# A change to a kernel

A Trainium2 kernel in Tile for eight cores. Each change is traced through the code before it is run; then its result is given, and at the end why.

## The inputs

From the reference program:

~~~python
kernel_name = 'mk_xattn_seq_d1_seqx_r2_14386f'
~~~

The reference program's inputs, by name, type and shape, before any split over the cores:

~~~text
x: bfloat16 [16, 256, 512]
ctx_512: bfloat16 [16, 256, 256]
fside_BxSxS_0: bfloat16 [16, 256, 256]
L0_xattn_a_ln1_g: bfloat16 [512]
L0_xattn_a_ln1_b: bfloat16 [512]
L0_xattn_a_ln2_g: bfloat16 [256]
L0_xattn_a_ln2_b: bfloat16 [256]
L0_xattn_a_Wq: bfloat16 [512, 512]
L0_xattn_a_bq: bfloat16 [512]
L0_xattn_a_Wk: bfloat16 [256, 512]
L0_xattn_a_bk: bfloat16 [512]
L0_xattn_a_Wv: bfloat16 [256, 512]
L0_xattn_a_bv: bfloat16 [512]
L0_xattn_a_Wo: bfloat16 [512, 512]
L0_xattn_a_bo: bfloat16 [512]
L0_xattn_v_ln1_g: bfloat16 [512]
L0_xattn_v_ln1_b: bfloat16 [512]
L0_xattn_v_ln2_g: bfloat16 [256]
L0_xattn_v_ln2_b: bfloat16 [256]
L0_xattn_v_Wq: bfloat16 [512, 512]
L0_xattn_v_bq: bfloat16 [512]
L0_xattn_v_Wk: bfloat16 [256, 512]
L0_xattn_v_bk: bfloat16 [512]
L0_xattn_v_Wv: bfloat16 [256, 512]
L0_xattn_v_bv: bfloat16 [512]
L0_xattn_v_Wo: bfloat16 [512, 512]
L0_xattn_v_bo: bfloat16 [512]
L0_xattn_ln_g: bfloat16 [512]
L0_xattn_ln_b: bfloat16 [512]
L0_xattn_fc_W: bfloat16 [512, 512]
L0_xattn_fc_b: bfloat16 [512]
~~~

## The kernel

This version passes the check below.

~~~python
from concourse import mybir
from concourse.libnrt import PhysicalAddress, get_dma_mask_from_physical, logical_to_physical_core_id
from concourse.masks import make_identity
F32 = mybir.dt.float32
BF = mybir.dt.bfloat16
ALU = mybir.AluOpType
ACTF = mybir.ActivationFunctionType
AX = mybir.AxisListType
ENG = mybir.EngineType
GROUPS = [list(range(8))]
EPS = 1e-5
SCALE = 512 ** -0.5
P = 128
QUART = ("core_a", "core_b")
ALL = ("core_a", "core_b", "hbm")
ARMS = 128
def input_shard_spec():
    spec = {
        "x": (ALL, None, None),
        "ctx_512": (ALL, None, None),
        "fside_BxSxS_0": (ALL, None, None),
    }
    for m in "av":
        n = f"L0_xattn_{m}_"
        spec[n + "Wq"] = (QUART, None)
        spec[n + "ln1_g"] = (QUART,)
        spec[n + "ln1_b"] = (QUART,)
        spec[n + "Wk"] = ("hbm", None)
        spec[n + "Wv"] = ("hbm", None)
        spec[n + "ln2_g"] = ("hbm",)
        spec[n + "ln2_b"] = ("hbm",)
        spec[n + "Wo"] = (None, QUART)
        spec[n + "bo"] = (QUART,)
    return spec
def route_to_rank0(arm):
    rank = arm.logical % 8
    phys0 = logical_to_physical_core_id(arm.logical - rank, arm.node_id_4, trn_type="TRN2")
    pa = PhysicalAddress.from_phys(phys0)
    return rank, pa, get_dma_mask_from_physical(arm.pa.phys, phys0)
ORDER = """
W Twq0 Twk0 eq0 Twq1 ek0 Twk1 eq1 A0 xs0 ek1 xs1 A1 vA_t Twv0 vA_e xr0 pe u ev0 xn0 Twv1 ue
B0 ev1 xn1 pw zs00 Tx0 Tx1 xe0 B1 pwe xe1 vB_t zs01 sendA vB_e zr0 pBe y zn00 zn01 Tz00 ye
ze00 Tz01 ze01 pc_ pce sendB rg t00 tA00 tD00 t01 vF_t vF_e xs2 xs3 fr fcs tA01 tD01 xr1
zs10 S0 fre S1 mx0 mx1 ex0 ccr xn2 cr ex1 pn0 Tx2 xn3 T0 cre zs11 Tx3 xe2 Oi0 pn1 xe3 Te0
zr1 T1 zn10 zn11 C0 Te1 Ce0 t10 tA10 tD10 O0 C1 Ce1 t11 tA11 tD11 os0 Oi1 or0 O1 on0 Tz10
os1 Tz11 ze10 or1 ze11 S2 V0 on1 S3 Ve0 mx2 V1 F0 Ve1 R0 mx3 ex2 F1 R1 pn2 ex3 T2 Te2 Oi2 C2
pn3 Ce2 T3 Te3 O2 C3 os2 Ce3 or2 Oi3 O3 on2 os3 V2 Ve2 or3 F2 on3 V3 R2 Ve3 F3 R3
""".split()
def kernel(tc, ins, outs):
    nc = tc.nc
    out = outs[0]
    PE, ACT, DVE, POOL = nc.tensor, nc.scalar, nc.vector, nc.gpsimd
    w = lambda m, n: ins[f"L0_xattn_{'av'[m]}_{n}"]
    with (
        tc.sbuf_pool(name="const", bufs=1) as cp,
        tc.sbuf_pool(name="work", bufs=4) as wk,
        tc.psum_pool(name="tp", bufs=2) as ptp,
        tc.psum_pool(name="po", bufs=3) as ppo,
        tc.psum_pool(name="pc", bufs=1) as ppc,
        tc.psum_pool(name="sc", bufs=2) as psc,
    ):
        nc.scalar.preload_act_table_set("natural_log_exp_and_others")
        allA = cp.tile([P, 8, 262], BF, name="allA")
        allB = cp.tile([P, 8, 258], BF, name="allB")
        payA = cp.tile([P, 262], BF, name="payA")
        payB = cp.tile([P, 258], BF, name="payB")
        recv = [cp.tile([P, 7, 512], BF, name=f"recv{t}") for t in range(4)]
        wq = [cp.tile([P, 512], BF, name=f"wq{m}") for m in range(2)]
        wkk = [cp.tile([P, 512], BF, name=f"wk{m}") for m in range(2)]
        wv = [cp.tile([P, 512], BF, name=f"wv{m}") for m in range(2)]
        wo = [cp.tile([P, 4, P], BF, name=f"wo{m}") for m in range(2)]
        fcw = cp.tile([P, 4, 512], BF, name="fcw")
        xt = [cp.tile([P, 512], BF, name=f"xt{t}") for t in range(4)]
        zt = [[cp.tile([P, 2, 256], BF, name=f"zt{b}{m}") for m in range(2)] for b in range(2)]
        xf = ins["x"].rearrange("b (t p) d -> p (b t) d", p=P)
        zf = [ins[n].rearrange("b (t p) d -> p (b t) d", p=P) for n in ("ctx_512", "fside_BxSxS_0")]
        fcv = ins["L0_xattn_fc_W"].rearrange("(c p) n -> p c n", p=P)
        def load_z(b):
            for m in range(2):
                nc.sync.dma_start(zt[b][m][:], zf[m][:, 2 * b:2 * b + 2, :])
        def load_x(b):
            for t in (2 * b, 2 * b + 1):
                nc.sync.dma_start(xt[t][:], xf[:, t, :])
        for m in range(2):
            nc.sync.dma_start(wq[m][:], w(m, "Wq")[:, :])
            nc.scalar.dma_start(wkk[m][:], w(m, "Wk")[:, :])
        load_x(0)
        load_z(0)
        for m in range(2):
            nc.sync.dma_start(wv[m][:], w(m, "Wv")[:, :])
            nc.sync.dma_start(wo[m][:], w(m, "Wo").rearrange("(c p) n -> p c n", p=P))
        load_x(1)
        load_z(1)
        for h in range(2):
            nc.sync.dma_start(fcw[:, 2 * h:2 * h + 2, :], fcv[:, 2 * h:2 * h + 2, :])
        ident = cp.tile([P, P], BF, name="ident")
        make_identity(nc, ident[:])
        warm = cp.tile([P, 512], BF, name="warm")
        DVE.memset(warm[:], 0.0)
        eps = cp.tile([P, 1], F32, name="eps")
        DVE.memset(eps[:], EPS)
        ones = cp.tile([1, P], BF, name="ones")
        DVE.memset(ones[:], 1.0)
        vec, span, col, colb = {}, {}, {}, {}
        groups = {
            "A": [(f"{nm}{m}", w(m, key), rows) for nm, key, rows in
                  (("bq", "bq", 4), ("b1", "ln1_b", 1), ("g1", "ln1_g", 1)) for m in range(2)],
            "B": [(f"{nm}{m}", w(m, key), rows) for nm, key, rows in
                  (("b2", "ln2_b", 1), ("bv", "bv", 4), ("bo", "bo", 1)) for m in range(2)],
            "F": [("lng", ins["L0_xattn_ln_g"], 4), ("lnb", ins["L0_xattn_ln_b"], 4)],
        }
        for tag, items in groups.items():
            v = vec[tag] = cp.tile([16, P], BF, name="vec" + tag)
            n = 0
            span[tag] = []
            for nm, src, rows in items:
                POOL.dma_start(v[n:n + rows, :], src[:].rearrange("(c p) -> c p", p=P))
                span[tag].append((nm, n, rows))
                n += rows
            if tag == "A":
                for m in range(2):
                    POOL.dma_start(payA[:, 260 + m:261 + m], w(m, "ln2_g")[:].unsqueeze(1))
        fcb = cp.tile([1, 512], BF, name="fcb")
        POOL.dma_start(fcb[:], ins["L0_xattn_fc_b"][:].unsqueeze(0))
        T = {}
        step = {}
        def stage(name):
            def keep(f):
                step[name] = f
            return keep
        def evac(eng, dst, src):
            if eng is ACT:
                eng.copy(dst, src)
            else:
                eng.tensor_copy(dst, src)
        def transposes(key, blocks):
            pt = T[key] = ptp.tile([P, 512], BF, name="ptp")
            for c, blk in enumerate(blocks):
                PE.transpose(pt[:, c * P:(c + 1) * P], blk, ident[:])
        blocks = lambda t: [t[:, c * P:(c + 1) * P] for c in range(4)]
        flat = lambda t: t[:].rearrange("p a b -> p (a b)")
        @stage("W")
        def _():
            pw = psc.tile([P, 2, 256], F32, name="psc")
            for _ in range(7):
                PE.matmul(pw[:].rearrange("p a b -> p (a b)"), warm[:, 0:P], warm[:], start=True, stop=True)
        wqT = [cp.tile([P, 512], BF, name=f"wqT{m}") for m in range(2)]
        wkT = [cp.tile([P, 512], BF, name=f"wkT{m}") for m in range(2)]
        wvT = [cp.tile([P, 512], BF, name=f"wvT{m}") for m in range(2)]
        xT = [cp.tile([P, 4, 256], BF, name=f"xT{b}") for b in range(2)]
        zn = [[cp.tile([P, 2, 256], BF, name=f"zn{b}{m}") for m in range(2)] for b in range(2)]
        zT = [[cp.tile([P, 2, 256], BF, name=f"zT{b}{m}") for m in range(2)] for b in range(2)]
        tT = [[cp.tile([P, 2, 256], BF, name=f"tT{b}{m}") for m in range(2)] for b in range(2)]
        for m in range(2):
            step[f"Twq{m}"] = lambda m=m: transposes(f"wq{m}", blocks(wq[m]))
            step[f"eq{m}"] = lambda m=m: ACT.copy(wqT[m][:], T[f"wq{m}"][:])
            step[f"Twk{m}"] = lambda m=m: transposes(f"wk{m}", blocks(wkk[m]))
            step[f"ek{m}"] = lambda m=m: DVE.tensor_copy(wkT[m][:], T[f"wk{m}"][:])
            step[f"Twv{m}"] = lambda m=m: transposes(f"wv{m}", blocks(wv[m]))
            step[f"ev{m}"] = lambda m=m: ACT.copy(wvT[m][:], T[f"wv{m}"][:])
        def vec_transpose(tag):
            n = span[tag][-1][1] + span[tag][-1][2]
            T["v" + tag] = ptp.tile([P, 512], BF, name="ptp")
            PE.transpose(T["v" + tag][:, :n], vec[tag][:n, :], ident[:n, :n])
        def vec_evac(tag):
            n = span[tag][-1][1] + span[tag][-1][2]
            vc = cp.tile([P, n], F32, name="vc" + tag)
            vcb = cp.tile([P, n], BF, name="vcb" + tag)
            DVE.tensor_copy(vc[:], T["v" + tag][:, :n])
            DVE.tensor_copy(vcb[:], T["v" + tag][:, :n])
            for nm, r, rows in span[tag]:
                col[nm], colb[nm] = vc[:, r:r + rows], vcb[:, r:r + rows]
        for tag in "ABF":
            step[f"v{tag}_t"] = lambda tag=tag: vec_transpose(tag)
            step[f"v{tag}_e"] = lambda tag=tag: vec_evac(tag)
        def project(key, wt, nm):
            pu = T[key] = ppc.tile([P, 512], F32, name="pc")
            for m in range(2):
                for c in range(4):
                    PE.matmul(pu[:, m * 4 + c:m * 4 + c + 1], wt[m][:, c * P:(c + 1) * P],
                              colb[f"{nm}{m}"], start=True, stop=True)
        def project_evac(key, nm, scale):
            u = T[key + "s"] = cp.tile([P, 8], BF, name=key + "s")
            for m in range(2):
                DVE.scalar_tensor_tensor(u[:, m * 4:m * 4 + 4], col[f"{nm}{m}"], scale,
                                         T[key][:, m * 4:m * 4 + 4], op0=ALU.mult, op1=ALU.add)
        def fold_a(m):
            if m == 0:
                T["pA"] = ppo.tile([P, 512], F32, name="po")
            for c in range(4):
                PE.matmul(T["pA"][:, m * P:(m + 1) * P], wqT[m][:, c * P:(c + 1) * P],
                          wkT[m][:, c * P:(c + 1) * P], start=c == 0, stop=c == 3)
        step["A0"], step["A1"] = lambda: fold_a(0), lambda: fold_a(1)
        step["u"] = lambda: project("u", wq, "b1")
        step["ue"] = lambda: project_evac("u", "bq", 0.25)
        @stage("pw")
        def _():
            for m in range(2):
                for c in range(4):
                    PE.matmul(T["u"][:, 8 + m:9 + m], wkT[m][:, c * P:(c + 1) * P],
                              T["us"][:, m * 4 + c:m * 4 + c + 1], start=c == 0, stop=c == 3)
        @stage("pe")
        def _():
            for m in range(2):
                DVE.tensor_scalar(payA[:, m * P:(m + 1) * P], T["pA"][:, m * P:(m + 1) * P],
                                  col[f"g1{m}"], None, op0=ALU.mult)
        @stage("pwe")
        def _():
            DVE.tensor_copy(payA[:, 256:258], T["u"][:, 8:10])
            DVE.tensor_sub(payA[:, 258:260], T["u"][:, 8:10], payA[:, 256:258])
        step["y"] = lambda: project("y", wv, "b2")
        step["ye"] = lambda: project_evac("y", "bv", 0.5)
        def fold_b(m):
            if m == 0:
                T["pB"] = ppo.tile([P, 512], F32, name="po")
            for c in range(4):
                PE.matmul(T["pB"][:, m * P:(m + 1) * P], wvT[m][:, c * P:(c + 1) * P],
                          wo[m][:, c, :], start=c == 0, stop=c == 3)
        step["B0"], step["B1"] = lambda: fold_b(0), lambda: fold_b(1)
        @stage("pc_")
        def _():
            for m in range(2):
                for c in range(4):
                    PE.matmul(T["y"][:, 8:9], wo[m][:, c, :], T["ys"][:, m * 4 + c:m * 4 + c + 1],
                              start=m + c == 0, stop=m + c == 4)
        @stage("pBe")
        def _():
            g2c = cp.tile([P, 2], F32, name="g2c")
            DVE.tensor_copy(g2c[:], payA[:, 260:262])
            for m in range(2):
                DVE.tensor_scalar(payB[:, m * P:(m + 1) * P], T["pB"][:, m * P:(m + 1) * P],
                                  g2c[:, m:m + 1], None, op0=ALU.mult)
        @stage("pce")
        def _():
            bo2 = cp.tile([P, 1], F32, name="bo2")
            DVE.tensor_add(bo2[:], col["bo0"], col["bo1"])
            ccl = cp.tile([P, 1], F32, name="ccl")
            DVE.scalar_tensor_tensor(ccl[:], bo2[:], 0.5, T["y"][:, 8:9], op0=ALU.mult, op1=ALU.add)
            DVE.tensor_copy(payB[:, 256:257], ccl[:])
            DVE.tensor_sub(payB[:, 257:258], ccl[:], payB[:, 256:257])
        def stats(src, mv):
            st = wk.tile([P, 6], F32, name="st", bufs=8)
            DVE.bn_stats(st[:], src)
            DVE.bn_aggr(mv, st[:])
        def rstd(dst, var):
            ACT.activation(dst, var, ACTF.Ln, bias=eps[:])
            ACT.activation(dst, dst, ACTF.Exp, scale=-0.5)
        def normalise(eng, dst, src, mv, rs):
            eng.tensor_scalar(dst, src, mv[:, 0:1], rs, op0=ALU.subtract, op1=ALU.mult)
        mvx = [cp.tile([P, 2, 2], F32, name=f"mvx{b}") for b in range(2)]
        rsx = [cp.tile([P, 2], F32, name=f"rsx{b}") for b in range(2)]
        mvz = [cp.tile([P, 4, 2], F32, name=f"mvz{b}") for b in range(2)]
        rsz = [cp.tile([P, 4], F32, name=f"rsz{b}") for b in range(2)]
        def x_norm(t):
            b, k = divmod(t, 2)
            xh = T[f"xh{t}"] = wk.tile([P, 512], BF, name="xh")
            normalise(DVE, xh[:], xt[t][:], mvx[b][:, k, :], rsx[b][:, k:k + 1])
        for t in range(4):
            b, k = divmod(t, 2)
            step[f"xs{t}"] = lambda t=t, b=b, k=k: stats(xt[t][:], mvx[b][:, k, :])
            step[f"xn{t}"] = lambda t=t: x_norm(t)
            step[f"Tx{t}"] = lambda t=t: transposes(f"x{t}", blocks(T[f"xh{t}"]))
            step[f"xe{t}"] = lambda t=t, b=b, k=k: ACT.copy(
                xT[b][:, :, k * P:(k + 1) * P], T[f"x{t}"][:].rearrange("p (c q) -> p c q", c=4))
        def z_stats(b, m):
            for k in range(2):
                stats(zt[b][m][:, k, :], mvz[b][:, 2 * m + k, :])
        def z_norm(b, m):
            for k in range(2):
                i = 2 * m + k
                normalise(DVE if b == 0 else POOL, zn[b][m][:, k, :], zt[b][m][:, k, :],
                          mvz[b][:, i, :], rsz[b][:, i:i + 1])
        for b in range(2):
            step[f"xr{b}"] = lambda b=b: rstd(rsx[b][:], mvx[b][:, :, 1])
            step[f"zr{b}"] = lambda b=b: rstd(rsz[b][:], mvz[b][:, :, 1])
            for m in range(2):
                step[f"zs{b}{m}"] = lambda b=b, m=m: z_stats(b, m)
                step[f"zn{b}{m}"] = lambda b=b, m=m: z_norm(b, m)
                step[f"Tz{b}{m}"] = lambda b=b, m=m: transposes(
                    f"z{b}{m}", [zn[b][m][:, k, d * P:(d + 1) * P] for d in range(2) for k in range(2)])
                step[f"ze{b}{m}"] = lambda b=b, m=m: ACT.copy(flat(zT[b][m]), T[f"z{b}{m}"][:])
        rg = cp.tile([P, 2, 2], F32, name="rg")
        g2f = cp.tile([P, 2, 2], F32, name="g2f")
        @stage("rg")
        def _():
            hl = cp.tile([P, 2, 4], F32, name="hl")
            DVE.tensor_reduce(
                hl[:], allA[:, :, 256:260].rearrange("p (i j) m -> p j m i", j=2), axis=AX.X, op=ALU.add)
            DVE.tensor_copy(g2f[:], allA[:, 0:2, 260:262])
            DVE.tensor_add(rg[:], hl[:, :, 0:2], hl[:, :, 2:4])
            DVE.tensor_mul(rg[:], rg[:], g2f[:])
        def t_mm(b, m):
            pt = T[f"t{b}{m}"] = ppo.tile([P, 512], F32, name="po")
            for j in range(2):
                for c in range(4):
                    PE.matmul(pt[:, j * 256:(j + 1) * 256], allA[:, 2 * c + j, m * P:(m + 1) * P],
                              xT[b][:, c, :], start=c == 0, stop=c == 3)
        for b in range(2):
            for m in range(2):
                step[f"t{b}{m}"] = lambda b=b, m=m: t_mm(b, m)
                step[f"tA{b}{m}"] = lambda b=b, m=m: ACT.activation(
                    tT[b][m][:, 0, :], T[f"t{b}{m}"][:, 0:256], ACTF.Identity,
                    bias=rg[:, 0, m:m + 1], scale=g2f[:, 0, m:m + 1])
                step[f"tD{b}{m}"] = lambda b=b, m=m: DVE.tensor_scalar(
                    tT[b][m][:, 1, :], T[f"t{b}{m}"][:, 256:512], g2f[:, 1, m:m + 1],
                    rg[:, 1, m:m + 1], op0=ALU.mult, op1=ALU.add)
        fcs = cp.tile([P, 4, 512], BF, name="fcs")
        frow = cp.tile([1, 512], BF, name="frow")
        crow = cp.tile([1, 512], BF, name="crow")
        @stage("fcs")
        def _():
            for c in range(4):
                POOL.tensor_scalar(fcs[:, c, :], fcw[:, c, :], col["lng"][:, c:c + 1], None, op0=ALU.mult)
        @stage("fr")
        def _():
            pF = T["fr"] = ppc.tile([P, 512], F32, name="pc")
            for c in range(4):
                PE.matmul(pF[0:1, :], colb["lnb"][:, c:c + 1], fcw[:, c, :], start=c == 0, stop=False)
            PE.matmul(pF[0:1, :], ones[:, 0:1], fcb[:], start=False, stop=True)
        step["fre"] = lambda: ACT.copy(frow[:], T["fr"][0:1, :])
        @stage("ccr")
        def _():
            ccf = cp.tile([P, 4], F32, name="ccf")
            DVE.tensor_reduce(
                ccf[:], allB[:, :, 256:258].rearrange("p (i j) h -> p i j h", j=2), axis=AX.XY, op=ALU.add)
            ccb = T["ccb"] = cp.tile([P, 4], BF, name="ccb")
            DVE.tensor_copy(ccb[:], ccf[:])
        @stage("cr")
        def _():
            pR = T["cr"] = ppc.tile([P, 512], F32, name="pc")
            for c in range(4):
                PE.matmul(pR[0:1, c * P:(c + 1) * P], T["ccb"][:, c:c + 1], ident[:], start=True, stop=True)
        step["cre"] = lambda: ACT.copy(crow[:], T["cr"][0:1, :])
        Bv = allB[:, :, 0:256].rearrange("p (i j) (m c) -> p j m i c", j=2, m=2)
        def S(t):
            b, k = divmod(t, 2)
            ps = T[f"S{t}"] = psc.tile([P, 2, 256], F32, name="psc")
            for m in range(2):
                for j in range(2):
                    PE.matmul(ps[:, m, :], tT[b][m][:, j, k * P:(k + 1) * P], zT[b][m][:, j, :],
                              start=j == 0, stop=j == 1)
        def row_max(t):
            mx = wk.tile([P, 2], F32, name="mx")
            DVE.reduce_max(mx[:].unsqueeze(2), T[f"S{t}"][:], axis=AX.X)
            nb = T[f"nb{t}"] = wk.tile([P, 2], F32, name="nb")
            DVE.tensor_scalar(nb[:], mx[:], -SCALE, None, op0=ALU.mult)
        def exps(t):
            pr = T[f"pr{t}"] = wk.tile([P, 2, 256], BF, name="pr")
            ls = T[f"ls{t}"] = wk.tile([P, 2], F32, name="ls")
            for m in range(2):
                ACT.activation(pr[:, m, :], T[f"S{t}"][:, m, :], ACTF.Exp, bias=T[f"nb{t}"][:, m:m + 1],
                               scale=SCALE, accum_out=ls[:, m:m + 1])
        def p_norm(t):
            rl = wk.tile([P, 2], F32, name="rl")
            DVE.reciprocal(rl[:], T[f"ls{t}"][:])
            pn = T[f"pn{t}"] = wk.tile([P, 2, 256], BF, name="pn")
            for m in range(2):
                DVE.tensor_scalar(pn[:, m, :], T[f"pr{t}"][:, m, :], rl[:, m:m + 1], None, op0=ALU.mult)
        def p_evac(t):
            pT = T[f"pT{t}"] = wk.tile([P, 4, P], BF, name="pT")
            DVE.tensor_copy(flat(pT), T[f"p{t}"][:])
        def ctx(t):
            b = t // 2
            pc = T[f"C{t}"] = ppc.tile([P, 512], F32, name="pc")
            for m in range(2):
                for d in range(2):
                    for k in range(2):
                        PE.matmul(pc[:, (2 * m + d) * P:(2 * m + d + 1) * P],
                                  zn[b][m][:, k, d * P:(d + 1) * P], T[f"pT{t}"][:, 2 * m + k, :],
                                  start=k == 0, stop=k == 1)
        def ctx_evac(t):
            cT = T[f"cT{t}"] = wk.tile([P, 4, P], BF, name="cT")
            ACT.copy(flat(cT), T[f"C{t}"][:])
        def o_init(t):
            po = T[f"o{t}"] = ppo.tile([P, 512], F32, name="po")
            PE.matmul(po[:], ident[:], xt[t][:], start=True, stop=False)
            PE.matmul(po[:], ones[:], crow[:], start=False, stop=False)
        def o_mm(t):
            for m in range(2):
                for d in range(2):
                    PE.matmul(T[f"o{t}"][:].rearrange("p (i c) -> p i c", i=4), T[f"cT{t}"][:, 2 * m + d, :],
                              Bv[:, d, m], start=False, stop=m + d == 2)
        def o_stats(t):
            T[f"mv{t}"] = wk.tile([P, 2], F32, name="mvo")
            stats(T[f"o{t}"][:], T[f"mv{t}"][:])
        def o_rstd(t):
            T[f"rs{t}"] = wk.tile([P, 1], F32, name="rso")
            rstd(T[f"rs{t}"][:], T[f"mv{t}"][:, 1:2])
        def o_norm(t):
            oh = T[f"oh{t}"] = wk.tile([P, 512], BF, name="oh")
            normalise(DVE, oh[:], T[f"o{t}"][:], T[f"mv{t}"], T[f"rs{t}"][:])
        def oT_evac(t):
            oT = T[f"oT{t}"] = wk.tile([P, 4, P], BF, name="oT")
            ACT.copy(flat(oT), T[f"v{t}"][:])
        def fc(t):
            po = T[f"o{t}"]
            PE.matmul(po[:], ones[:], frow[:], start=False, stop=False, skip_group_check=True)
            for c in range(4):
                PE.matmul(po[:], T[f"oT{t}"][:, c, :], fcs[:, c, :], start=False, stop=c == 3,
                          skip_group_check=True)
        of = out.rearrange("(r b) (t p) d -> p (b t) r d", b=2, p=P)
        coll = tc.collective(replica_groups=GROUPS, sems=6,
                             shared_outs=[allA[:], allB[:]] + [r[:] for r in recv])
        def result(t):
            res = wk.tile([P, 512], BF, name="res")
            ACT.copy(res[:], T[f"o{t}"][:])
            for arm in tc.SwitchCoreId([ENG.Pool, ENG.SP], n=ARMS):
                rank, pa, mask = route_to_rank0(arm)
                if rank:
                    cc.remote_dma(recv[t][:, rank - 1, :], res[:], remote_sem=cc.sems[2 + t],
                                  pid=pa.pnc, routing_id=pa.rid, dma_engine_mask=mask)
                else:
                    masks = [get_dma_mask_from_physical(
                        logical_to_physical_core_id(arm.logical + r, arm.node_id_4, trn_type="TRN2"),
                        arm.pa.phys) for r in range(1, 8)]
                    nc.sync.dma_start(of[:, t, 0], res[:])
                    cc.wait_inc(cc.sems[2 + t], sum(k.bit_count() for k in masks), acquire=[recv[t][:]])
                    nc.sync.dma_start(of[:, t, 1:8], recv[t][:])
        for t in range(4):
            for nm, f in (("S", S), ("mx", row_max), ("ex", exps), ("pn", p_norm), ("Te", p_evac), ("C", ctx),
                          ("Ce", ctx_evac), ("Oi", o_init), ("O", o_mm), ("os", o_stats), ("or", o_rstd),
                          ("on", o_norm), ("Ve", oT_evac), ("F", fc), ("R", result)):
                step[f"{nm}{t}"] = lambda f=f, t=t: f(t)
            step[f"T{t}"] = lambda t=t: transposes(
                f"p{t}", [T[f"pn{t}"][:, m, k * P:(k + 1) * P] for m in range(2) for k in range(2)])
            step[f"V{t}"] = lambda t=t: transposes(f"v{t}", blocks(T[f"oh{t}"]))
        def send(pay, every, s):
            inc = cc.remote_dma_broadcast_einops(every[:], pay[:], remote_sem=cc.sems[s],
                                                 repeat="R p f -> S p R f")
            return lambda: cc.wait_inc(cc.sems[s], inc, acquire=[every[:]])
        with coll as cc, tc.manual_schedule(engines={ENG.PE, ENG.Activation, ENG.DVE}):
            for name in ORDER:
                if name == "sendA":
                    T["waitA"] = send(payA, allA, 0)
                elif name == "sendB":
                    waitB = send(payB, allB, 1)
                    T["waitA"]()
                    waitB()
                else:
                    step[name]()
~~~

## The check

Each version is built for the chip and then run in the instruction-level simulator with its race detector on. The run must end, and the outputs must be finite and agree with the reference within bounds. A version can fail by a data race, a semaphore race, a deadlock, NaN or inf, wrong values, a read of memory that it has not written, or a refusal by the build. The simulator fills memory that was never written with NaN and refuses most reads of bytes that still belong to an earlier tile. Tile gives a tile its slot at its first write; tiles of one tag take their slots in the order in which the code first writes them, while other ready work may be reordered; a deadlock over slots is found when the kernel is built. The race detector takes semaphore waits and drains, with what follows from them, as order. Queue order serves between TensorE's matmuls and transposes, except in the row-tile case below; on another engine it does not order a compute instruction's write after an earlier compute instruction's read, whatever the distance. It also counts as data races, when nothing orders them, two engines on one PSUM bank and 32-partition quadrant, reads included; two matmuls from different row tiles of one tiling mode into one bank and quadrant; and two Pool instructions in which different Q7 cores both read or both write the same 16 partitions, the cores being counted from each operand's start partition. A wait on an engine's compute instruction covers its earlier compute instructions. Most reads of SBUF or PSUM bytes last written under another tensor's name are refused, padding included.

## Change 1, to the kernel above

~~~diff
--- before.py
+++ after.py
@@ -38,17 +38,21 @@
     pa = PhysicalAddress.from_phys(phys0)
     return rank, pa, get_dma_mask_from_physical(arm.pa.phys, phys0)
 ORDER = """
-W Twq0 Twk0 eq0 Twq1 ek0 Twk1 eq1 A0 xs0 ek1 xs1 A1 vA_t Twv0 vA_e xr0 pe u ev0 xn0 Twv1 ue
-B0 ev1 xn1 pw zs00 Tx0 Tx1 xe0 B1 pwe xe1 vB_t zs01 sendA vB_e zr0 pBe y zn00 zn01 Tz00 ye
-ze00 Tz01 ze01 pc_ pce sendB rg t00 tA00 tD00 t01 vF_t vF_e xs2 xs3 fr fcs tA01 tD01 xr1
-zs10 S0 fre S1 mx0 mx1 ex0 ccr xn2 cr ex1 pn0 Tx2 xn3 T0 cre zs11 Tx3 xe2 Oi0 pn1 xe3 Te0
-zr1 T1 zn10 zn11 C0 Te1 Ce0 t10 tA10 tD10 O0 C1 Ce1 t11 tA11 tD11 os0 Oi1 or0 O1 on0 Tz10
-os1 Tz11 ze10 or1 ze11 S2 V0 on1 S3 Ve0 mx2 V1 F0 Ve1 R0 mx3 ex2 F1 R1 pn2 ex3 T2 Te2 Oi2 C2
-pn3 Ce2 T3 Te3 O2 C3 os2 Ce3 or2 Oi3 O3 on2 os3 V2 Ve2 or3 F2 on3 V3 R2 Ve3 F3 R3
+W Twk0 Twk1 ek0:D ek1:D Twq0 xs0 Twq1 eq0:A xs1 eq1:A A0 vA_t A1 vA_e Twv0 xr0 zs01 u pe:A
+xn1:P Twv1 ev0:A ue zs00 pw ev1:A B0 xn0:A B1 pwe Tx1 xs2 sendA zr0 Tx0 xe1:A pBe:D zn00:A
+vB_t xe0:D vB_e xs3 y zn01:A Tz00 ye vF_t t01 rg ze00:A vF_e xr1 zs10 pc_ tA01:A Tz01 xn3:P
+t00 pce xn2:A tD01:D ze01:A zs11 Tx2 sendB tA00:A fr tD00:D zr1 xe2:D zn10:A S0 fre:D S1 mx0
+zn11:A Tx3 Tz10 mx1 cm ex0 xe3:D ze10:D ccr t11 ex1 cme:D pn0 fs2:P cr pn1 tD11:A Tz11 fs3:D
+T0 cre:A t10 tA11:D Te0:A xc0:D xc2:P ze11:A xc3:D C0 tD10:A tA10:D T1 Ce0:A S3 fs0:P Te1:A
+O0 mx3 ex3 xc1:P C1 ob0:D S2 Ce1:A os0 fs1:P V0 O1 Ve0:A of0:D pn3 or0 mx2 T3 ob1:D F0 ex2
+Te3:D of1:D V1 pn2 C3 Ve1:A R0 T2 Ce3:A F1 os1 Te2:D or1 O3 R1 C2 ob3:A os3 Ce2:A of3:P V3
+or3 Ve3:D O2 Fa3 ob2:D Fb3 Ra3 V2 os2 Ve2:A of2:D or2 F2 Rb3 R2
 """.split()
+WAVES = {"0": (0, 0, 512), "1": (1, 0, 512), "2": (2, 0, 512), "a3": (3, 0, 256), "b3": (3, 256, 256)}
 def kernel(tc, ins, outs):
     nc = tc.nc
     out = outs[0]
+    ENGINES = {"A": nc.scalar, "D": nc.vector, "P": nc.gpsimd}
     PE, ACT, DVE, POOL = nc.tensor, nc.scalar, nc.vector, nc.gpsimd
     w = lambda m, n: ins[f"L0_xattn_{'av'[m]}_{n}"]
     with (
@@ -64,7 +68,7 @@
         allB = cp.tile([P, 8, 258], BF, name="allB")
         payA = cp.tile([P, 262], BF, name="payA")
         payB = cp.tile([P, 258], BF, name="payB")
-        recv = [cp.tile([P, 7, 512], BF, name=f"recv{t}") for t in range(4)]
+        recv = {w: cp.tile([P, 7, WAVES[w][2]], BF, name="recv" + w) for w in WAVES}
         wq = [cp.tile([P, 512], BF, name=f"wq{m}") for m in range(2)]
         wkk = [cp.tile([P, 512], BF, name=f"wk{m}") for m in range(2)]
         wv = [cp.tile([P, 512], BF, name=f"wv{m}") for m in range(2)]
@@ -84,6 +88,9 @@
         for m in range(2):
             nc.sync.dma_start(wq[m][:], w(m, "Wq")[:, :])
             nc.scalar.dma_start(wkk[m][:], w(m, "Wk")[:, :])
+        vecA = cp.tile([16, P], BF, name="vecA")
+        for m in range(2):
+            nc.scalar.dma_start(vecA[4 * m:4 * m + 4, :], w(m, "bq")[:].rearrange("(c p) -> c p", p=P))
         load_x(0)
         load_z(0)
         for m in range(2):
@@ -110,11 +117,12 @@
             "F": [("lng", ins["L0_xattn_ln_g"], 4), ("lnb", ins["L0_xattn_ln_b"], 4)],
         }
         for tag, items in groups.items():
-            v = vec[tag] = cp.tile([16, P], BF, name="vec" + tag)
+            v = vec[tag] = vecA if tag == "A" else cp.tile([16, P], BF, name="vec" + tag)
             n = 0
             span[tag] = []
             for nm, src, rows in items:
-                POOL.dma_start(v[n:n + rows, :], src[:].rearrange("(c p) -> c p", p=P))
+                if not nm.startswith("bq"):
+                    POOL.dma_start(v[n:n + rows, :], src[:].rearrange("(c p) -> c p", p=P))
                 span[tag].append((nm, n, rows))
                 n += rows
             if tag == "A":
@@ -128,6 +136,11 @@
             def keep(f):
                 step[name] = f
             return keep
+        def scaled(eng, dst, src, scale):
+            if eng is ACT:
+                ACT.activation(dst, src, ACTF.Identity, scale=scale)
+            else:
+                DVE.tensor_scalar(dst, src, scale, None, op0=ALU.mult)
         def evac(eng, dst, src):
             if eng is ACT:
                 eng.copy(dst, src)
@@ -153,11 +166,11 @@
         tT = [[cp.tile([P, 2, 256], BF, name=f"tT{b}{m}") for m in range(2)] for b in range(2)]
         for m in range(2):
             step[f"Twq{m}"] = lambda m=m: transposes(f"wq{m}", blocks(wq[m]))
-            step[f"eq{m}"] = lambda m=m: ACT.copy(wqT[m][:], T[f"wq{m}"][:])
+            step[f"eq{m}"] = lambda e, m=m: evac(e, wqT[m][:], T[f"wq{m}"][:])
             step[f"Twk{m}"] = lambda m=m: transposes(f"wk{m}", blocks(wkk[m]))
-            step[f"ek{m}"] = lambda m=m: DVE.tensor_copy(wkT[m][:], T[f"wk{m}"][:])
+            step[f"ek{m}"] = lambda e, m=m: evac(e, wkT[m][:], T[f"wk{m}"][:])
             step[f"Twv{m}"] = lambda m=m: transposes(f"wv{m}", blocks(wv[m]))
-            step[f"ev{m}"] = lambda m=m: ACT.copy(wvT[m][:], T[f"wv{m}"][:])
+            step[f"ev{m}"] = lambda e, m=m: evac(e, wvT[m][:], T[f"wv{m}"][:])
         def vec_transpose(tag):
             n = span[tag][-1][1] + span[tag][-1][2]
             T["v" + tag] = ptp.tile([P, 512], BF, name="ptp")
@@ -200,10 +213,9 @@
                     PE.matmul(T["u"][:, 8 + m:9 + m], wkT[m][:, c * P:(c + 1) * P],
                               T["us"][:, m * 4 + c:m * 4 + c + 1], start=c == 0, stop=c == 3)
         @stage("pe")
-        def _():
-            for m in range(2):
-                DVE.tensor_scalar(payA[:, m * P:(m + 1) * P], T["pA"][:, m * P:(m + 1) * P],
-                                  col[f"g1{m}"], None, op0=ALU.mult)
+        def _(e):
+            for m in range(2):
+                scaled(e, payA[:, m * P:(m + 1) * P], T["pA"][:, m * P:(m + 1) * P], col[f"g1{m}"])
         @stage("pwe")
         def _():
             DVE.tensor_copy(payA[:, 256:258], T["u"][:, 8:10])
@@ -224,12 +236,11 @@
                     PE.matmul(T["y"][:, 8:9], wo[m][:, c, :], T["ys"][:, m * 4 + c:m * 4 + c + 1],
                               start=m + c == 0, stop=m + c == 4)
         @stage("pBe")
-        def _():
+        def _(e):
             g2c = cp.tile([P, 2], F32, name="g2c")
             DVE.tensor_copy(g2c[:], payA[:, 260:262])
             for m in range(2):
-                DVE.tensor_scalar(payB[:, m * P:(m + 1) * P], T["pB"][:, m * P:(m + 1) * P],
-                                  g2c[:, m:m + 1], None, op0=ALU.mult)
+                scaled(e, payB[:, m * P:(m + 1) * P], T["pB"][:, m * P:(m + 1) * P], g2c[:, m:m + 1])
         @stage("pce")
         def _():
             bo2 = cp.tile([P, 1], F32, name="bo2")
@@ -246,39 +257,47 @@
             ACT.activation(dst, var, ACTF.Ln, bias=eps[:])
             ACT.activation(dst, dst, ACTF.Exp, scale=-0.5)
         def normalise(eng, dst, src, mv, rs):
-            eng.tensor_scalar(dst, src, mv[:, 0:1], rs, op0=ALU.subtract, op1=ALU.mult)
+            if eng is ACT:
+                nb = wk.tile([P, 1], F32, name="nbias", bufs=8)
+                DVE.scalar_tensor_tensor(nb[:], mv[:, 0:1], -1.0, rs, op0=ALU.mult, op1=ALU.mult)
+                ACT.activation(dst, src, ACTF.Identity, bias=nb[:], scale=rs)
+            else:
+                eng.tensor_scalar(dst, src, mv[:, 0:1], rs, op0=ALU.subtract, op1=ALU.mult)
         mvx = [cp.tile([P, 2, 2], F32, name=f"mvx{b}") for b in range(2)]
         rsx = [cp.tile([P, 2], F32, name=f"rsx{b}") for b in range(2)]
         mvz = [cp.tile([P, 4, 2], F32, name=f"mvz{b}") for b in range(2)]
         rsz = [cp.tile([P, 4], F32, name=f"rsz{b}") for b in range(2)]
-        def x_norm(t):
+        def x_norm(e, t):
             b, k = divmod(t, 2)
             xh = T[f"xh{t}"] = wk.tile([P, 512], BF, name="xh")
-            normalise(DVE, xh[:], xt[t][:], mvx[b][:, k, :], rsx[b][:, k:k + 1])
+            normalise(e, xh[:], xt[t][:], mvx[b][:, k, :], rsx[b][:, k:k + 1])
         for t in range(4):
             b, k = divmod(t, 2)
             step[f"xs{t}"] = lambda t=t, b=b, k=k: stats(xt[t][:], mvx[b][:, k, :])
-            step[f"xn{t}"] = lambda t=t: x_norm(t)
+            step[f"xn{t}"] = lambda e, t=t: x_norm(e, t)
             step[f"Tx{t}"] = lambda t=t: transposes(f"x{t}", blocks(T[f"xh{t}"]))
-            step[f"xe{t}"] = lambda t=t, b=b, k=k: ACT.copy(
-                xT[b][:, :, k * P:(k + 1) * P], T[f"x{t}"][:].rearrange("p (c q) -> p c q", c=4))
+            step[f"xe{t}"] = lambda e, t=t, b=b, k=k: evac(
+                e, xT[b][:, :, k * P:(k + 1) * P], T[f"x{t}"][:].rearrange("p (c q) -> p c q", c=4))
         def z_stats(b, m):
+            st = [wk.tile([P, 6], F32, name="st", bufs=8) for _ in range(2)]
             for k in range(2):
-                stats(zt[b][m][:, k, :], mvz[b][:, 2 * m + k, :])
-        def z_norm(b, m):
+                DVE.bn_stats(st[k][:], zt[b][m][:, k, :])
+            for k in range(2):
+                DVE.bn_aggr(mvz[b][:, 2 * m + k, :], st[k][:])
+        def z_norm(e, b, m):
             for k in range(2):
                 i = 2 * m + k
-                normalise(DVE if b == 0 else POOL, zn[b][m][:, k, :], zt[b][m][:, k, :],
+                normalise(e, zn[b][m][:, k, :], zt[b][m][:, k, :],
                           mvz[b][:, i, :], rsz[b][:, i:i + 1])
         for b in range(2):
             step[f"xr{b}"] = lambda b=b: rstd(rsx[b][:], mvx[b][:, :, 1])
             step[f"zr{b}"] = lambda b=b: rstd(rsz[b][:], mvz[b][:, :, 1])
             for m in range(2):
                 step[f"zs{b}{m}"] = lambda b=b, m=m: z_stats(b, m)
-                step[f"zn{b}{m}"] = lambda b=b, m=m: z_norm(b, m)
+                step[f"zn{b}{m}"] = lambda e, b=b, m=m: z_norm(e, b, m)
                 step[f"Tz{b}{m}"] = lambda b=b, m=m: transposes(
                     f"z{b}{m}", [zn[b][m][:, k, d * P:(d + 1) * P] for d in range(2) for k in range(2)])
-                step[f"ze{b}{m}"] = lambda b=b, m=m: ACT.copy(flat(zT[b][m]), T[f"z{b}{m}"][:])
+                step[f"ze{b}{m}"] = lambda e, b=b, m=m: evac(e, flat(zT[b][m]), T[f"z{b}{m}"][:])
         rg = cp.tile([P, 2, 2], F32, name="rg")
         g2f = cp.tile([P, 2, 2], F32, name="g2f")
         @stage("rg")
@@ -286,7 +305,7 @@
             hl = cp.tile([P, 2, 4], F32, name="hl")
             DVE.tensor_reduce(
                 hl[:], allA[:, :, 256:260].rearrange("p (i j) m -> p j m i", j=2), axis=AX.X, op=ALU.add)
-            DVE.tensor_copy(g2f[:], allA[:, 0:2, 260:262])
+            DVE.tensor_scalar(g2f[:], allA[:, 0:2, 260:262], SCALE, None, op0=ALU.mult)
             DVE.tensor_add(rg[:], hl[:, :, 0:2], hl[:, :, 2:4])
             DVE.tensor_mul(rg[:], rg[:], g2f[:])
         def t_mm(b, m):
@@ -295,29 +314,41 @@
                 for c in range(4):
                     PE.matmul(pt[:, j * 256:(j + 1) * 256], allA[:, 2 * c + j, m * P:(m + 1) * P],
                               xT[b][:, c, :], start=c == 0, stop=c == 3)
+        def t_evac(e, b, m, j):
+            dst, src = tT[b][m][:, j, :], T[f"t{b}{m}"][:, j * 256:(j + 1) * 256]
+            g, r = g2f[:, j, m:m + 1], rg[:, j, m:m + 1]
+            if e is ACT:
+                ACT.activation(dst, src, ACTF.Identity, bias=r, scale=g)
+            else:
+                DVE.tensor_scalar(dst, src, g, r, op0=ALU.mult, op1=ALU.add)
         for b in range(2):
             for m in range(2):
                 step[f"t{b}{m}"] = lambda b=b, m=m: t_mm(b, m)
-                step[f"tA{b}{m}"] = lambda b=b, m=m: ACT.activation(
-                    tT[b][m][:, 0, :], T[f"t{b}{m}"][:, 0:256], ACTF.Identity,
-                    bias=rg[:, 0, m:m + 1], scale=g2f[:, 0, m:m + 1])
-                step[f"tD{b}{m}"] = lambda b=b, m=m: DVE.tensor_scalar(
-                    tT[b][m][:, 1, :], T[f"t{b}{m}"][:, 256:512], g2f[:, 1, m:m + 1],
-                    rg[:, 1, m:m + 1], op0=ALU.mult, op1=ALU.add)
+                step[f"tA{b}{m}"] = lambda e, b=b, m=m: t_evac(e, b, m, 0)
+                step[f"tD{b}{m}"] = lambda e, b=b, m=m: t_evac(e, b, m, 1)
         fcs = cp.tile([P, 4, 512], BF, name="fcs")
-        frow = cp.tile([1, 512], BF, name="frow")
-        crow = cp.tile([1, 512], BF, name="crow")
-        @stage("fcs")
-        def _():
-            for c in range(4):
-                POOL.tensor_scalar(fcs[:, c, :], fcw[:, c, :], col["lng"][:, c:c + 1], None, op0=ALU.mult)
+        fmean = cp.tile([P, 512], F32, name="fmean")
+        frow = cp.tile([P, 512], BF, name="frow")
+        crow = cp.tile([P, 512], BF, name="crow")
+        rows = lambda c: c.broadcast_to([P, P])
+        @stage("cm")
+        def _():
+            pM = T["cm"] = ppc.tile([P, 512], F32, name="pc")
+            for c in range(4):
+                PE.matmul(pM[:], rows(colb["lng"][:, c:c + 1]), fcw[:, c, :], start=c == 0, stop=c == 3)
+        step["cme"] = lambda e: scaled(e, fmean[:], T["cm"][:], 1.0 / 512)
+        def fc_scale(e, c):
+            e.scalar_tensor_tensor(fcs[:, c, :], fcw[:, c, :], col["lng"][:, c:c + 1], fmean[:],
+                                   op0=ALU.mult, op1=ALU.subtract)
+        for c in range(4):
+            step[f"fs{c}"] = lambda e, c=c: fc_scale(e, c)
         @stage("fr")
         def _():
             pF = T["fr"] = ppc.tile([P, 512], F32, name="pc")
             for c in range(4):
-                PE.matmul(pF[0:1, :], colb["lnb"][:, c:c + 1], fcw[:, c, :], start=c == 0, stop=False)
-            PE.matmul(pF[0:1, :], ones[:, 0:1], fcb[:], start=False, stop=True)
-        step["fre"] = lambda: ACT.copy(frow[:], T["fr"][0:1, :])
+                PE.matmul(pF[:], rows(colb["lnb"][:, c:c + 1]), fcw[:, c, :], start=c == 0, stop=False)
+            PE.matmul(pF[:], ones[:], fcb[:], start=False, stop=True)
+        step["fre"] = lambda e: evac(e, frow[:], T["fr"][:])
         @stage("ccr")
         def _():
             ccf = cp.tile([P, 4], F32, name="ccf")
@@ -329,8 +360,11 @@
         def _():
             pR = T["cr"] = ppc.tile([P, 512], F32, name="pc")
             for c in range(4):
-                PE.matmul(pR[0:1, c * P:(c + 1) * P], T["ccb"][:, c:c + 1], ident[:], start=True, stop=True)
-        step["cre"] = lambda: ACT.copy(crow[:], T["cr"][0:1, :])
+                PE.matmul(pR[:, c * P:(c + 1) * P], rows(T["ccb"][:, c:c + 1]), ident[:], start=True, stop=True)
+        step["cre"] = lambda e: evac(e, crow[:], T["cr"][:])
+        xc = [cp.tile([P, 512], BF, name=f"xc{t}") for t in range(4)]
+        for t in range(4):
+            step[f"xc{t}"] = lambda e, t=t: e.tensor_add(xc[t][:], xt[t][:], crow[:])
         Bv = allB[:, :, 0:256].rearrange("p (i j) (m c) -> p j m i c", j=2, m=2)
         def S(t):
             b, k = divmod(t, 2)
@@ -340,25 +374,22 @@
                     PE.matmul(ps[:, m, :], tT[b][m][:, j, k * P:(k + 1) * P], zT[b][m][:, j, :],
                               start=j == 0, stop=j == 1)
         def row_max(t):
-            mx = wk.tile([P, 2], F32, name="mx")
-            DVE.reduce_max(mx[:].unsqueeze(2), T[f"S{t}"][:], axis=AX.X)
             nb = T[f"nb{t}"] = wk.tile([P, 2], F32, name="nb")
-            DVE.tensor_scalar(nb[:], mx[:], -SCALE, None, op0=ALU.mult)
+            DVE.reduce_max(nb[:].unsqueeze(2), T[f"S{t}"][:], axis=AX.X, negate=True)
         def exps(t):
             pr = T[f"pr{t}"] = wk.tile([P, 2, 256], BF, name="pr")
             ls = T[f"ls{t}"] = wk.tile([P, 2], F32, name="ls")
             for m in range(2):
                 ACT.activation(pr[:, m, :], T[f"S{t}"][:, m, :], ACTF.Exp, bias=T[f"nb{t}"][:, m:m + 1],
-                               scale=SCALE, accum_out=ls[:, m:m + 1])
+                               accum_out=ls[:, m:m + 1])
         def p_norm(t):
-            rl = wk.tile([P, 2], F32, name="rl")
-            DVE.reciprocal(rl[:], T[f"ls{t}"][:])
             pn = T[f"pn{t}"] = wk.tile([P, 2, 256], BF, name="pn")
             for m in range(2):
-                DVE.tensor_scalar(pn[:, m, :], T[f"pr{t}"][:, m, :], rl[:, m:m + 1], None, op0=ALU.mult)
-        def p_evac(t):
+                DVE.tensor_scalar(pn[:, m, :], T[f"pr{t}"][:, m, :], T[f"ls{t}"][:, m:m + 1], None,
+                                  op0=ALU.divide)
+        def p_evac(e, t):
             pT = T[f"pT{t}"] = wk.tile([P, 4, P], BF, name="pT")
-            DVE.tensor_copy(flat(pT), T[f"p{t}"][:])
+            evac(e, flat(pT), T[f"p{t}"][:])
         def ctx(t):
             b = t // 2
             pc = T[f"C{t}"] = ppc.tile([P, 512], F32, name="pc")
@@ -368,73 +399,83 @@
                         PE.matmul(pc[:, (2 * m + d) * P:(2 * m + d + 1) * P],
                                   zn[b][m][:, k, d * P:(d + 1) * P], T[f"pT{t}"][:, 2 * m + k, :],
                                   start=k == 0, stop=k == 1)
-        def ctx_evac(t):
+        def ctx_evac(e, t):
             cT = T[f"cT{t}"] = wk.tile([P, 4, P], BF, name="cT")
-            ACT.copy(flat(cT), T[f"C{t}"][:])
-        def o_init(t):
+            evac(e, flat(cT), T[f"C{t}"][:])
+        def o_mm(t):
             po = T[f"o{t}"] = ppo.tile([P, 512], F32, name="po")
-            PE.matmul(po[:], ident[:], xt[t][:], start=True, stop=False)
-            PE.matmul(po[:], ones[:], crow[:], start=False, stop=False)
-        def o_mm(t):
+            PE.matmul(po[:], ident[:], xc[t][:], start=True, stop=False)
             for m in range(2):
                 for d in range(2):
-                    PE.matmul(T[f"o{t}"][:].rearrange("p (i c) -> p i c", i=4), T[f"cT{t}"][:, 2 * m + d, :],
+                    PE.matmul(po[:].rearrange("p (i c) -> p i c", i=4), T[f"cT{t}"][:, 2 * m + d, :],
                               Bv[:, d, m], start=False, stop=m + d == 2)
+        def o_evac(e, t):
+            ob = T[f"ob{t}"] = wk.tile([P, 512], BF, name="ob")
+            evac(e, ob[:], T[f"o{t}"][:])
         def o_stats(t):
             T[f"mv{t}"] = wk.tile([P, 2], F32, name="mvo")
             stats(T[f"o{t}"][:], T[f"mv{t}"][:])
         def o_rstd(t):
             T[f"rs{t}"] = wk.tile([P, 1], F32, name="rso")
             rstd(T[f"rs{t}"][:], T[f"mv{t}"][:, 1:2])
-        def o_norm(t):
-            oh = T[f"oh{t}"] = wk.tile([P, 512], BF, name="oh")
-            normalise(DVE, oh[:], T[f"o{t}"][:], T[f"mv{t}"], T[f"rs{t}"][:])
-        def oT_evac(t):
+        def o_row(e, t):
+            r = T[f"of{t}"] = wk.tile([P, 512], F32, name="of")
+            e.tensor_add(r[:], T[f"ob{t}"][:], frow[:])
+        def oT_evac(e, t):
             oT = T[f"oT{t}"] = wk.tile([P, 4, P], BF, name="oT")
-            ACT.copy(flat(oT), T[f"v{t}"][:])
-        def fc(t):
-            po = T[f"o{t}"]
-            PE.matmul(po[:], ones[:], frow[:], start=False, stop=False, skip_group_check=True)
-            for c in range(4):
-                PE.matmul(po[:], T[f"oT{t}"][:, c, :], fcs[:, c, :], start=False, stop=c == 3,
-                          skip_group_check=True)
+            evac(e, flat(oT), T[f"v{t}"][:])
+        def fc(w):
+            t, lo, n = WAVES[w]
+            pf = T["F" + w] = ppo.tile([P, 512], F32, name="po")
+            for c in range(4):
+                PE.matmul(pf[:, 0:n], T[f"oT{t}"][:, c, :], fcs[:, c, lo:lo + n], start=c == 0, stop=c == 3)
         of = out.rearrange("(r b) (t p) d -> p (b t) r d", b=2, p=P)
-        coll = tc.collective(replica_groups=GROUPS, sems=6,
-                             shared_outs=[allA[:], allB[:]] + [r[:] for r in recv])
-        def result(t):
-            res = wk.tile([P, 512], BF, name="res")
-            ACT.copy(res[:], T[f"o{t}"][:])
+        coll = tc.collective(replica_groups=GROUPS, sems=2 + len(WAVES),
+                             shared_outs=[allA[:], allB[:]] + [r[:] for r in recv.values()])
+        def result(w):
+            t, lo, n = WAVES[w]
+            sem = cc.sems[2 + list(WAVES).index(w)]
+            res = wk.tile([P, n], BF, name=f"res{n}")
+            DVE.scalar_tensor_tensor(res[:], T["F" + w][:, 0:n], T[f"rs{t}"][:], T[f"of{t}"][:, lo:lo + n],
+                                     op0=ALU.mult, op1=ALU.add)
             for arm in tc.SwitchCoreId([ENG.Pool, ENG.SP], n=ARMS):
                 rank, pa, mask = route_to_rank0(arm)
                 if rank:
-                    cc.remote_dma(recv[t][:, rank - 1, :], res[:], remote_sem=cc.sems[2 + t],
+                    cc.remote_dma(recv[w][:, rank - 1, :], res[:], remote_sem=sem,
                                   pid=pa.pnc, routing_id=pa.rid, dma_engine_mask=mask)
                 else:
                     masks = [get_dma_mask_from_physical(
                         logical_to_physical_core_id(arm.logical + r, arm.node_id_4, trn_type="TRN2"),
                         arm.pa.phys) for r in range(1, 8)]
-                    nc.sync.dma_start(of[:, t, 0], res[:])
-                    cc.wait_inc(cc.sems[2 + t], sum(k.bit_count() for k in masks), acquire=[recv[t][:]])
-                    nc.sync.dma_start(of[:, t, 1:8], recv[t][:])
+                    nc.sync.dma_start(of[:, t, 0, lo:lo + n], res[:])
+                    cc.wait_inc(sem, sum(k.bit_count() for k in masks), acquire=[recv[w][:]])
+                    nc.sync.dma_start(of[:, t, 1:8, lo:lo + n], recv[w][:])
         for t in range(4):
-            for nm, f in (("S", S), ("mx", row_max), ("ex", exps), ("pn", p_norm), ("Te", p_evac), ("C", ctx),
-                          ("Ce", ctx_evac), ("Oi", o_init), ("O", o_mm), ("os", o_stats), ("or", o_rstd),
-                          ("on", o_norm), ("Ve", oT_evac), ("F", fc), ("R", result)):
+            for nm, f in (("S", S), ("mx", row_max), ("ex", exps), ("pn", p_norm), ("C", ctx),
+                          ("O", o_mm), ("os", o_stats), ("or", o_rstd)):
                 step[f"{nm}{t}"] = lambda f=f, t=t: f(t)
+            for nm, f in (("Te", p_evac), ("Ce", ctx_evac), ("ob", o_evac), ("of", o_row), ("Ve", oT_evac)):
+                step[f"{nm}{t}"] = lambda e, f=f, t=t: f(e, t)
             step[f"T{t}"] = lambda t=t: transposes(
                 f"p{t}", [T[f"pn{t}"][:, m, k * P:(k + 1) * P] for m in range(2) for k in range(2)])
-            step[f"V{t}"] = lambda t=t: transposes(f"v{t}", blocks(T[f"oh{t}"]))
+            step[f"V{t}"] = lambda t=t: transposes(f"v{t}", blocks(T[f"ob{t}"]))
+        for wave in WAVES:
+            step["F" + wave] = lambda wave=wave: fc(wave)
+            step["R" + wave] = lambda wave=wave: result(wave)
         def send(pay, every, s):
             inc = cc.remote_dma_broadcast_einops(every[:], pay[:], remote_sem=cc.sems[s],
                                                  repeat="R p f -> S p R f")
             return lambda: cc.wait_inc(cc.sems[s], inc, acquire=[every[:]])
         with coll as cc, tc.manual_schedule(engines={ENG.PE, ENG.Activation, ENG.DVE}):
-            for name in ORDER:
+            for token in ORDER:
+                name, _, eng = token.partition(":")
                 if name == "sendA":
-                    T["waitA"] = send(payA, allA, 0)
+                    wait_a = send(payA, allA, 0)
                 elif name == "sendB":
-                    waitB = send(payB, allB, 1)
-                    T["waitA"]()
-                    waitB()
+                    wait_b = send(payB, allB, 1)
+                    wait_a()
+                    wait_b()
+                elif eng:
+                    step[name](ENGINES[eng])
                 else:
                     step[name]()
~~~

### Trace

1. The diff, hunk by hunk.
- ORDER is rewritten with engine suffixes; WAVES has five waves, and wave 3 is split into column halves.
- recv becomes a dict of five tiles, the same bytes in total.
- vecA is made early; the two bq loads move to the ACT queue and the rest stay on Pool.
- `scaled` is new, and eq/ek/ev/pe/pBe/xe/ze/Te/Ce/Ve take an engine.
- normalise gets an ACT form with tag nbias, bufs 8.
- z_stats writes two `st` tiles, then aggregates both.
- g2f is multiplied by SCALE; exps drops its scale; row_max uses negate; p_norm divides.
- frow and crow grow to 128 rows; fmean, the fs steps, xc, ob and of are new; o_norm and Oi go.
- fc gets its own po tile; result is a fused DVE op; semaphores go from 6 to 7.

2. Algebra of the tail. LN(o)·g·W + b·W + fcb + o is the target. fcs[k,n] = g_k W_kn − (1/512)Σ g W, so ob·fcs = Σ(o−mean) g W, because Σ_k o_k·fmean_n = mean·Σ g W. Multiplying by rs and adding `of` = ob + frow gives the target. In `cm`, lhsT is a column of lng broadcast to [P,P], so every output row m holds Σ_p lng[p]·fcw[p,n]; summed over four chunks and scaled by 1/512 it is the mean. The residual now comes from bf16 ob, about 2^-9 relative, and the output is bf16 already. Values hold.

3. Score scale. t = g2f·(pt + hl sum). The code has `rg = (hl0+hl1)·g2f` after g2f takes SCALE, so both terms carry SCALE once. S is then already scaled; `negate=True` gives −max, and Exp with bias −max and scale 1 matches the old form. In the `rg` stage the order is g2f, then the add, then the mul, all on DVE under Tile's semaphores.

4. ACT normalise: nb = mean·(−1)·rs, then Identity(rs·x + nb). This is (x−mean)·rs. `nb[:]` and rs are [P,1] fp32 and legal as bias and scale pointers. The ninth waits for the first's ACT reader, which is much earlier in ORDER, so no cycle arises.

5. ORDER's producers, first trips. Twk0 and Twk1 take both ptp slots; ek0 and ek1 read them. Twq0 then takes slot 0 after ek0, and Twq1 slot 1 after ek1. A0 follows eq0:A and eq1:A. vA_t comes next on ptp after Twq0's reader eq0, and vA_e reads it; Twv0 takes Twq1's slot, eq1 being earlier. `u` needs colb from vA_e, which precedes it. pe:A needs pA from A0 and A1, both earlier, and col g1. Twv1 follows vA_e. ue, then pw, then pwe are ordered. B0 needs evac ev0 and B1 needs ev1, both before. vB_t and vB_e precede y.

6. The rest of ptp in order: Tx1, Tx0, vB_t, Tz00, vF_t, Tz01, Tx2, Tx3, Tz10, Tz11, T0, T1, V0, T3, V1, T2, V3, V2. Does each have the tile two before it read earlier in ORDER? Tx1 follows Twv0 (ev0 earlier); Tx0 follows Twv1 (ev1 earlier). vB_t needs xe1, which is before it. Tz00 needs xe0, before it. vF_t needs vB_e, before it. Tz01 needs ze00:A, before it. Tx2 needs vF_e, before it. Tx3 needs ze01, before it. Tz10 needs xe2:D, before it. Tz11 needs xe3:D, before it. T0 needs ze10:D, before it. T1 needs ze11:A, before it. V0 needs Te0:A, before it. T3 needs Te1:A, before it. V1 needs Ve0, before it. T2 needs Te3:D, before it. V3 needs Ve1, before it. V2 needs Te2:D, before it. No cycle over ptp.

7. The po tag, three slots: pA, pB, t01, t00, t11, t10, O0, O1, F0, F1, O3, O2, Fa3, Fb3, F2. t00 needs pA read by pe: earlier. t11 needs pBe: earlier. t10 needs t01's tA01 and tD01: both earlier. O0 needs t00's tA00 and tD00: earlier. O1 needs t11's tD11 and tA11: both before. F0 needs t10's tD10 and tA10: before. F1 needs O0's readers ob0 and os0; both stand earlier.

8. O3 needs O1's readers os1 and ob1. ORDER reads "C3 Ve1:A R0 T2 Ce3:A F1 os1 Te2:D or1 O3", so os1 and ob1 precede. O2 needs F0's reader R0: earlier. Fa3 needs F1's reader R1: "or1 O3 R1", earlier. Fb3 needs O3's readers ob3 and os3: earlier. F2 needs O2's ob2 and os2: before it. All close.

9. The pc tag, one slot: u, y, fr, cm, cr, C0, C1, C3, C2. y follows pwe; fr must follow pce: "pce" precedes "fr". cm follows fre:D; cr follows cme:D; C0 follows cre:A. C1 follows Ce0; C3 needs Ce1, earlier; C2 needs Ce3, earlier. psc: W, S0, S1, S3, S2. S3 needs S0's mx0 and ex0, earlier; S2 needs S1's mx1 and ex1, where "ex1" must appear. The tokens near there are "mx1 cm ex0 xe3:D ze10:D ccr t11 ex1", so it stands. W has no reader and frees on its own matmuls.

10. Data uses that ORDER must place first. S0 needs tT[0][·] from tA00, tD00, tA01, tD01 and zT[0] from ze00 and ze01: all before. S3 and S2 need tT[1] from tD11, tA11, tD10, tA10 and zT[1] from ze10, ze11: before. t01 stands before `rg`, and both follow sendB's wait in the old order. In the new one `t01 rg` come before sendB, while `wait_a()` is called only inside the sendB branch. So what orders t_mm's read of allA after the broadcast lands?

11. The lines: sendA runs `remote_dma_broadcast_einops(every[:], ...)` and returns a closure; only `cc.wait_inc(cc.sems[s], inc, acquire=[every[:]])` acquires allA. Tokens: "sendA zr0 Tx0 ... vF_t t01 rg ze00:A vF_e xr1 zs10 pc_ tA01:A Tz01 xn3:P t00 pce xn2:A tD01:D ze01:A zs11 Tx2 sendB". At t01 the program has emitted no wait on sems[0]. The matmul reads `allA[:, 2 * c + j, m * P:(m + 1) * P]` with seven of eight blocks arriving from other cores. In the version before, "sendB rg t00" put waitA ahead of both.

12. Could the send itself count as a local writer that Tile tracks? The wait exists as a separate call with `acquire`, which marks where the data may be read; a local send completion would not cover peers' writes in any case. Could the manual schedule place the wait earlier? The PE, ACT and DVE order is the code's, and the wait is traced after t01, so t01 has no dependence on it. The acquire, if it writes allA for Tile, would even be ordered after t01's read.

13. How this shows: t01 reads allA on PE once xT[0] is there (xe0:D) and the PE steps ahead of it in ORDER are done, with no wait for the other cores' shards, while remote writes to the same bytes may be in flight or not begun. Either the bytes are unwritten, which the simulator refuses, or the unordered write and read is a race. allA is a const tile with its own slot, and the send accesses it before t01. Whether the builder regards allA as written at t01 rests on the collective's code, which is not printed.

14. Remaining places. `xc0:D`, then P for xc1 and xc2: SBUF adds, Pool legal, after cre. xc1 precedes O1. fs0..fs3 all precede F0 and follow cme. Pool's scalar_tensor_tensor has SBUF operands only (fmean is SBUF). The five send semaphores index 2 to 6 of 7. The vecA rows: bq at 0..7, then 8..11, under one name.

15. Weighing. Slots, algebra and operand legality close. The early t01 and rg reads of allA do not: seven shards have no wait before them on any schedule. The forecast is a failure at that read; an unordered remote write against the PE read is the likeliest report, with unwritten memory close behind, since peers need microseconds to deliver.

Verdict before the run: it fails with a data race (chance of passing: 6 in 100).

### Result

The version was refused by the build.

~~~text
ValueError: I-570: Engine Pool is invalid for TensorScalarPtr instruction. Must be DVE. A scalar_tensor_tensor runs only on the Vector engine (DVE), and the compiler refuses the program. Use nc.vector.scalar_tensor_tensor
~~~

## Trying a fix

The build refuses `scalar_tensor_tensor` on Pool. The change's `fc_scale` issues it on the engine of its suffix: `fs3:D` is legal, but `fs2:P`, `fs0:P` and `fs1:P` are not. Step 14 looked only at operand spaces. The repair puts all four on DVE; every operand is ready there, since `vF_e` and `cme:D` come earlier and `F0` later. `xn1:P` and `xn3:P` use `tensor_scalar`, and the other Pool suffixes use `tensor_add`. The refusal hides the fault of steps 10 to 13: `t01` and `rg` read `allA` before `wait_a()`, reached only at `sendB`, and an acquire orders later accesses alone. The wait must be declared before `t01`. Right after `sendA` suits, because a declaration holds no engine and leaves ORDER's early reads in place.

~~~diff
--- before.py
+++ after.py
@@ -43,7 +43,7 @@
 vB_t xe0:D vB_e xs3 y zn01:A Tz00 ye vF_t t01 rg ze00:A vF_e xr1 zs10 pc_ tA01:A Tz01 xn3:P
 t00 pce xn2:A tD01:D ze01:A zs11 Tx2 sendB tA00:A fr tD00:D zr1 xe2:D zn10:A S0 fre:D S1 mx0
-zn11:A Tx3 Tz10 mx1 cm ex0 xe3:D ze10:D ccr t11 ex1 cme:D pn0 fs2:P cr pn1 tD11:A Tz11 fs3:D
-T0 cre:A t10 tA11:D Te0:A xc0:D xc2:P ze11:A xc3:D C0 tD10:A tA10:D T1 Ce0:A S3 fs0:P Te1:A
-O0 mx3 ex3 xc1:P C1 ob0:D S2 Ce1:A os0 fs1:P V0 O1 Ve0:A of0:D pn3 or0 mx2 T3 ob1:D F0 ex2
+zn11:A Tx3 Tz10 mx1 cm ex0 xe3:D ze10:D ccr t11 ex1 cme:D pn0 fs2:D cr pn1 tD11:A Tz11 fs3:D
+T0 cre:A t10 tA11:D Te0:A xc0:D xc2:P ze11:A xc3:D C0 tD10:A tA10:D T1 Ce0:A S3 fs0:D Te1:A
+O0 mx3 ex3 xc1:P C1 ob0:D S2 Ce1:A os0 fs1:D V0 O1 Ve0:A of0:D pn3 or0 mx2 T3 ob1:D F0 ex2
 Te3:D of1:D V1 pn2 C3 Ve1:A R0 T2 Ce3:A F1 os1 Te2:D or1 O3 R1 C2 ob3:A os3 Ce2:A of3:P V3
 or3 Ve3:D O2 Fa3 ob2:D Fb3 Ra3 V2 os2 Ve2:A of2:D or2 F2 Rb3 R2
@@ -472,7 +472,7 @@
                 if name == "sendA":
                     wait_a = send(payA, allA, 0)
+                    wait_a()
                 elif name == "sendB":
                     wait_b = send(payB, allB, 1)
-                    wait_a()
                     wait_b()
                 elif eng:
~~~

All four `fs` steps become legal and still precede `F0`. With the wait declared at `sendA`, `t01` and `rg` wait for the count of all shards. Every core's first broadcast needs no data but its own `payA`, while `pce` and `sendB` follow `rg`, so no cycle forms between cores. The remaining risks are forms the refused build may not have reached, such as `negate=True`, the stationary operand from `broadcast_to`, seven semaphores and `ALU.divide`. These weigh modestly. Chance of passing: 77 in 100.

The patched version stopped with an error in the simulator.

~~~text
concourse.bass_interp.WorkerFailure: Worker process crashed during simulation: 1 (exit code 1)
Worker 1 raised NotImplementedError: DVE TensorScalarPtr wait:S[Activation_88]>=30 out=[dt.bfloat16@pn_567_set:[[512, 128], [1, 256]]] in=[dt.bfloat16@pr_543_set:[[512, 128], [1, 256]], dt.float32@ls_544_set:[[2, 128], [1, 1]]] op0=AluOpType.divide reverse0=False op1=AluOpType.bypass reverse1=False apply_transpose=False is_tensor_scalar_addr=False is_scalar_tensor_tensor=False is_tensor_tensor_scan=False negate_second_output=False  update:S[DVE_88]++1 layer=timed_kernel: divide has no VectorE implementation on trn2 (neuron-cc rejects it); use GpSimd
~~~

### A second try, on top of the first

The first faults are gone: the version builds, and the simulator gets as far as a `p_norm` instruction. Another fault, which the refusal had hidden, now shows. The message names a DVE TensorScalarPtr with input `pr_543`, scalar `ls_544`, output `pn_567` and `op0=AluOpType.divide`, and says that divide has no VectorE implementation on trn2. These are the tiles of `p_norm`, where the change dropped `DVE.reciprocal` and the multiply and set `op0=ALU.divide`. All four `pn` steps share that function, and no other printed line divides. The repair has to form `pr / ls` from operations that DVE has. The message offers GpSimd, but that would take the step off the engine that the change gave it. The reciprocal and multiply of the passing version keep the engine and every place in ORDER.

~~~diff
--- before.py
+++ after.py
@@ -384,8 +384,9 @@
                                accum_out=ls[:, m:m + 1])
         def p_norm(t):
+            rl = wk.tile([P, 2], F32, name="rl")
+            DVE.reciprocal(rl[:], T[f"ls{t}"][:])
             pn = T[f"pn{t}"] = wk.tile([P, 2, 256], BF, name="pn")
             for m in range(2):
-                DVE.tensor_scalar(pn[:, m, :], T[f"pr{t}"][:, m, :], T[f"ls{t}"][:, m:m + 1], None,
-                                  op0=ALU.divide)
+                DVE.tensor_scalar(pn[:, m, :], T[f"pr{t}"][:, m, :], rl[:, m:m + 1], None, op0=ALU.mult)
         def p_evac(e, t):
             pT = T[f"pT{t}"] = wk.tile([P, 4, P], BF, name="pT")
~~~

The multiply by a reciprocal is the form that passed before, and its small `rl` tile has four slots for four uses, so neither space nor slots tighten. The earlier instructions, `t01`, `rg` and the negated maximum among them, have already run in the simulator without a report. What remains untried is the tail: the `xc` and `of` adds, the split of wave 3, seven semaphores and the final accuracy. The trace found these sound. Chance of passing: 85 in 100.

The patched version passed the check.

The run confirms the three mends together; none was tested alone, and the patched version was not run on a chip. They cure the refusal, the early reads of `allA` and the unsupported division. Given up are Pool as the engine of `fs0`, `fs1` and `fs2`, and the direct `ALU.divide`.

## Why change 1 failed

The deciding rule comes from the build: a fused `scalar_tensor_tensor` belongs to the Vector engine alone. The passing kernel scaled `fcs` with `POOL.tensor_scalar` and one scalar, a form that the build accepts on Pool, so it never met the rule. The name TensorScalarPtr does not tell the two apart: the second message prints it for a `tensor_scalar` too, with `is_scalar_tensor_tensor=False`.

Two further rules decide the faults behind the refusal. Of the accesses to the acquired buffer, a declared wait orders only those that are traced after it. Before the change `waitA` stood ahead of `rg` and `t00`, which protected every read of `allA`. And an operation must exist on the engine that runs it: the simulator has no division on VectorE for trn2. `DVE.reciprocal` followed by a multiply had kept `p_norm` clear of that.

On a chip. The build refuses this version, so no program exists and nothing reaches a chip.

The trace in hindsight. Step 14 went wrong: "Pool's scalar_tensor_tensor has SBUF operands only (fmean is SBUF)." It checked the memory and assumed that Pool may run this form of the instruction. The printed code hinted otherwise: every `scalar_tensor_tensor` in the passing kernel is a DVE call, and the old Pool step used `tensor_scalar`.

Steps 10 to 13 rightly found that `t01` and `rg` were traced before the wait on `allA`. The build refusal came first, so no run shows what that order alone would have done. Step 15 forecast a data race, and its "operand legality close" repeats the error of step 14.

Step 1 noted "p_norm divides", but no later step asked whether DVE has `ALU.divide`. The first try did not mend it either, and its run stopped there.

To carry over. When a change passes an engine as a parameter or swaps an operation, list each engine that the schedule gives it and check that the engine has that form of the instruction and that operation, not only that its operands lie in a memory it reaches.
